# A change to a kernel

A Trainium2 kernel in raw Bass. Each change is traced through the code before it is run; then its result is given, and at the end why.

## The inputs

From the reference program:

~~~python
kernel_name = 'mk_flamingo_gated_d1_seqx_r2_8a8de3'
~~~

The reference program's inputs, by name, type and shape:

~~~text
x: float32 [8, 224, 2048]
ctx_1024: float32 [8, 750, 512]
mask_SxS2_ff0: float32 [224, 750]
g_xattn: float32 [1]
g_ffn: float32 [1]
L0_ffn_Wq: float32 [64, 2048]
L0_ffn_Wr: float32 [48, 64]
L0_ffn_aux_keys: float32 [512, 64]
L0_ffn_aux_values: float32 [512, 2048]
L0_ffn_Wvd: float32 [128, 2048]
L0_ffn_Wvu: float32 [2048, 128]
L0_ffn_Wu1: float32 [512, 2048]
L0_ffn_bu1: float32 [512]
L0_ffn_Wu2: float32 [1, 512]
L0_ffn_bu2: float32 [1]
L0_ffn_gate_w1: float32 []
L0_ffn_gate_bias: float32 []
L0_ffn_log_rel: float32 [512]
~~~

## The kernel

This version passes the check below. Parts that the changes do not touch are left out, as marked.

~~~python
from contextlib import ExitStack
import concourse.bass as bass
from concourse import mybir
ALU = mybir.AluOpType
ACT = mybir.ActivationFunctionType
AX = mybir.AxisListType
F32 = mybir.dt.float32
BF16 = mybir.dt.bfloat16
BATCH, SEQ, HID = 8, 224, 2048
CTX, CDIM = 750, 512
HEADS, KV = 32, 8
REP = HEADS // KV
D = HID // HEADS
GW = REP * D
TOP = 128
REST = SEQ - TOP
QUAD = TOP // REP
NB = REST // QUAD
NCH = 6
CW = 768
LAST = CTX - 5 * 128
MAIN = 512
HALF = 64
GROUPS = BATCH * KV
PAIRS = GROUPS // 2
UNITS = REP + NB
NU = GROUPS * UNITS
NP = NU // 2
EPS = 1e-5
BOT, RDIM, NSLOT, TOPK, VB, F1 = 64, 48, 512, 8, 128, HID // 4
KC = HID // 128
ROWS = BATCH * SEQ
TILES = ROWS // 128
B_TILES = TILES - BATCH
TAU_LOW, TAU_HIGH, EARLY_EXIT = 0.5, 2.0, 0.05
STAGE_SLOTS = 3
LATE_STATS = {1: (4, 5), 2: (6, 7), 3: (8, 9), 4: (10, 11), 5: (12, 13)}
EARLY = 3
EARLY_AT = GROUPS - 1 - 4 * EARLY
SECOND = (4, 0, 1, 2, 3, 5, 6)
LOG_STEP = 6
Z_HALVED = 5
WVU_PIECES = range(4, 8)
FINISH = {8: (0, 1), 9: (2, 3), 10: (4, 5), 11: (6, 7), 12: (8, 9), 13: (10,), 14: (11, 12, 13)}
GATES = (range(0, 7), range(7, 9), range(9, 10), range(10, 11), range(11, 12), range(12, 13))
ONE_EXP_CAP = 80.0
EULER = 2.718281828459045
RING = 4
QUARTERED = 4
APART = 3
def high(ap):
    return ap.bitcast(BF16)[..., 1::2]
def chunk_rows(c):
    return LAST if c == NCH - 1 else 128
def flamingo_block(nc, x_top, x_rest, k_t, v_rows, mask, g_x, av_t, wvd_t, w1_t, wq_t, wr, wr_rows_in, keys_t, log_rel, rel, b1, w2, wvu_t,
                   scalars, spill, out):
    with ExitStack() as ctx:
        def sb(name, shape, dt=F32):
            return ctx.enter_context(nc.sbuf_tensor(name, shape, dt))
        def pb(name, shape):
            return ctx.enter_context(nc.psum_tensor(name, shape, F32))
        def sem(name):
            return ctx.enter_context(nc.semaphore(name))
        ident = sb("ident", [128, 128])
# ... lines 65 to 70 left out
        quad = sb("quad", [128, 128])
# ... lines 72 to 74 left out
        own_sum = sb("own_sum", [128, NB])
        ln_mv = sb("ln_mv", [128, 1 + NB, 2])
# ... lines 77 to 111 left out
        KEEP = BATCH * HID + KC * F1 + KC * F1 // 2 + 2 * KC * BOT + 2 * NSLOT
        SHARED = 23368
# ... lines 114 to 144 left out
        s_sb = carve("attention", [128, RING, CW])
        p_sb = carve("attention", [128, RING, CW])
# ... lines 147 to 168 left out
        v2 = carve("ffn", [128, 4, VB])
        w_rows = carve("ffn", [128, NSLOT])
        b1_rows = carve("ffn", [128, F1])
        w2_rows = carve("ffn", [128, F1])
        w_t = carve("ffn", [128, 4, 128])
        z_cat = carve("ffn", [128, TILES, 2, 128], BF16)
        v2_hi = carve("ffn", [128, 4, VB], BF16)
        carve("ffn", [128, 8])
        q_aug = carve("ffn", [128, 128])
        q_cat = carve("ffn", [128, 128], BF16)
        rel_rows = carve("ffn", [128, NSLOT])
        q_tmp = carve("ffn", [128, BOT])
        q_rows = carve("ffn", [128, BOT])
        g_rows = carve("ffn", [128, F1])
        wvu = carve("ffn", [128, HID])
        psum = pb("psum", [128, 8, 512])
        flat_ps = psum[:, :, :].rearrange("p b n -> p (b n)")
        mix_ps = psum[:, 6:8, :]
        turned_ps = psum[:, 4:6, 0:CW // 2].rearrange("p h (c q) -> p h c q", q=HALF)
        def score_at(s):
            return 2 * 512 * s
        consts_set = sem("consts_set")
        ident_ready = sem("ident_ready")
        pads_zero = sem("pads_zero")
        gx_loaded = sem("gx_loaded")
        gx_tanh = sem("gx_tanh")
        mask_loaded = sem("mask_loaded")
        mask_rest_loaded = sem("mask_rest_loaded")
        quad_set = sem("quad_set")
        own_merged = sem("own_merged")
        own_averaged = sem("own_averaged")
        own_step = sem("own_step")
        own_spread = sem("own_spread")
        rest_joined = sem("rest_joined")
        rest_widened = sem("rest_widened")
        top_loaded = [sem(f"top_loaded{b}") for b in range(BATCH)]
        rest_loaded = [sem(f"rest_loaded{i}") for i in range(3)]
        top_summed = sem("top_summed")
        rest_summed = sem("rest_summed")
# ... lines 208 to 230 left out
        maxed = sem("maxed")
        exped = sem("exped")
        turned = sem("turned")
        evac_a = sem("evac_a")
# ... lines 235 to 309 left out
        def place(i):
            return divmod(i, UNITS)
        def unit(n):
            both, at = divmod(n, 2 * UNITS)
            return (2 * both, at) if at < UNITS else (2 * both + 1, SECOND[at - UNITS])
        FIRST_TURNS = (range(0, 2), range(2, 4), range(4, 7))
        FIRST_BANK = (1, 0, 1)
        def part_turns(part):
            return range(0, 4) if part == 0 else range(4, 7)
        def part_bank(part):
            return 1 - part
        def parts_split(both, part):
            return 2 * both + 2 + part
        ALL_PARTS = parts_split(PAIRS - 1, 1)
        def rows_of(t):
            return xa[:, t, :] if t < BATCH else x2b[:, t - BATCH, :]
        def finish_part(t, i):
            tiles = FINISH.get(t, ())
            if len(tiles) == 1:
                return (tiles[0], i // 2) if i % 2 == 0 else None
            return (tiles[i // 4], i % 4) if tiles else None
        ORDER = [u for t in sorted(FINISH) for u in FINISH[t]]
        def parts_before(u, n):
            return 4 * ORDER.index(u) + n
        TAIL = FINISH[TILES]
        TAIL_SEQ = (7, 0, 1, 3, 4, 5, 2, 7, 0, 1, 3, 4)
        TAIL_BANKS = {(u, n): TAIL_SEQ[4 * i + n] for i, u in enumerate(TAIL) for n in range(4)}
        def tail_user(u, n):
            at = 4 * TAIL.index(u) + n
            users = [k for k in range(at) if TAIL_SEQ[k] == TAIL_SEQ[at]]
            return users[-1] if users else None
        def aux_ps(u, n):
            return psum[:, TAIL_BANKS.get((u, n), 7), :]
        FIRST = -3
        def moves(g):
            return 64 * ((g - APART) // 2 + 1)
        @block.sync
        def _(sp):
            def load_rest(b):
                sp.dma_start(xb[:, b % 3], x_rest[b]).then_inc(rest_loaded[b % 3], 16)
            def load_top(b):
                sp.dma_start(xa[:, b, :], x_top[b]).then_inc(top_loaded[b], 16)
            def load_k(g):
                for part in range(2):
                    sp.dma_start(k_raw[D * part:D * part + D, g % 2, :], k_t[g]).then_inc(k_loaded[g % 2], 16)
            def load_k_apart(g):
                if g > APART:
                    sp.wait_ge(k_split, g)
                for part in range(2):
                    cols = slice(CTX // 2 * part, CTX // 2 * part + CTX // 2)
                    sp.dma_start(k_apart[D * part:D * part + D, :], k_t[g][:, cols]).then_inc(k_apart_loaded, 16)
            def move_k_lo(g):
                sp.wait_ge(k_split, g + 1)
                for part in range(2):
                    cols = slice(CTX // 2 * part, CTX // 2 * part + CTX // 2)
                    for s in range(2):
                        sp.dma_start(k_lo[D * s:D * s + D, g % 2, cols],
                                     k_apart_lo[D * part:D * part + D, 0:CTX // 2]).then_inc(k_lo_moved[g % 2], 16)
            def load_v(g):
                sp.dma_start(v_raw[:, g % 3, :, 0:D], v_rows[g].rearrange("p (c d) -> p c d", c=NCH)).then_inc(v_loaded[g % 3], 16)
            def gather_rest(b):
                sp.wait_ge(rest_summed, b + 1)
                for r in range(REP):
                    sp.dma_start(gathered[:, :, r, :], stats_rest[QUAD * r:QUAD * r + QUAD]).then_inc(rest_gathered, 16)
            def spread_rest(b):
                sp.wait_ge(rest_merged, b)
                for r in range(REP):
                    sp.dma_start(ln_mv[QUAD * r:QUAD * r + QUAD, 1:1 + NB, :], mv_rest[:]).then_inc(rest_spread, 16)
            def spill_rest(b, quads=range(REP)):
                sp.wait_ge(x_added, KV * (b + 1))
                for r in quads:
                    for j in range(NB):
                        at = b * REST + j * QUAD
                        sp.dma_start(spill[at:at + QUAD].rearrange("i (g r d) -> i g r d", g=KV, r=REP)[:, :, r, :],
                                     xb[QUAD * r:QUAD * r + QUAD, b % 3, j].rearrange("i (g d) -> i g d", g=KV)).then_inc(spilled[b % 3], 16)
# ... lines 385 to 396 left out
            def load_small():
                for dst, src in ((wr_t[:, :], wr), (wr_rows[:, :], wr_rows_in), (scal, scalars), (keys_raw[0:BOT, :], keys_t), (keys_raw[BOT:128, :], keys_t)):
                    sp.dma_start(dst[:], src).then_inc(small_loaded, 16)
                sp.wait_ge(pads_set, 1)
                sp.dma_start(rk_aug[BOT:BOT + 1, :], log_rel).then_inc(rel_loaded, 16)
            def load_w1(i):
                sp.dma_start(w1_raw[:, 4 * i:4 * i + 4, :], w1_t[i]).then_inc(w1_loaded[i], 16)
# ... lines 404 to 442 left out
            def load_piece(i):
                slot = i % STAGE_SLOTS
                sp.dma_start(av_stage[:, slot], av_t[i]).then_inc(v2_loaded[slot], 16)
                sp.dma_start(wvd_stage[:, slot], wvd_t[i]).then_inc(v2_loaded[slot], 16)
            for b in (BATCH - 2, BATCH - 3):
                sp.wait_ge(spilled[b % 3], 16 * REP * NB * (b // 3 + 1))
            sp.wait_ge(scored, NU)
            sp.dma_start(wvu, wvu_t).then_inc(wvu_loaded, 16)
            sp.dma_start(b1_rows, b1).then_inc(rows_loaded, 16)
# ... lines 452 to 473 left out
        def _(pool):
            pool.memset(ident[:, :], 0.0).then_inc(consts_set, 1)
            pool.wait_ge(consts_set, 1)
            pool.affine_select(out=ident[:, :], in_=ident[:, :], compare_op=ALU.not_equal, fill=1.0,
# ... lines 478 to 485 left out
            pool.wait_ge(consts_set, 2)
            pool.memset(quad[:, :], 0.0).then_inc(quad_set, 1)
            for q in range(REP):
                pool.wait_ge(quad_set, q + 1)
# ... lines 490 to 492 left out
            def root(i, cols):
                if i == 0:
                    pool.wait_ge(top_merged, 1)
                elif i == 1:
                    pool.wait_ge(rest_joined, 1)
                else:
                    pool.wait_ge(rest_spread, 16 * REP * (i - 1))
                    pool.wait_ge(top_merged, i)
                pool.tensor_scalar(ln_ve[:, cols], ln_mv[:, cols, 1], EPS, float(D), ALU.add, ALU.mult).then_inc(ln_ve_done, 1)
            def factors(i, cols):
                pool.wait_ge(ln_ve_done, i + 1)
# ... lines 504 to 511 left out
                pool.wait_ge(ln_scale_done, 2 * i + 1)
                pool.tensor_tensor(ln_neg[:, cols], ln_mv[:, cols, 0], ln_scale[:, cols], ALU.mult).then_inc(ln_scale_done, 1)
                pool.wait_ge(ln_scale_done, 2 * i + 2)
                pool.tensor_tensor(ln_bias[:, cols], ln_neg[:, cols], ln_minus[:, cols], ALU.mult).then_inc(ln_done, 1)
            def split_k(g):
                if g < APART:
                    pool.wait_ge(k_loaded[g % 2], 32 * (g // 2 + 1))
                    if g >= 2:
                        pool.wait_ge(scored, UNITS * (g - 1) + (g + 1) % 2)
                    pool.tensor_tensor(k_lo[:, g % 2, :], k_raw[:, g % 2, :], high(k_raw[:, g % 2, :]), ALU.subtract).then_inc(k_split, 1)
                    return
                pool.wait_ge(k_apart_loaded, 32 * (g - APART + 1))
                if g > APART:
                    pool.wait_ge(k_lo_moved[(g - 1) % 2], moves(g - 1))
                pool.tensor_tensor(k_apart_lo[:, 0:CTX // 2], k_apart[:, :], high(k_apart[:, :]), ALU.subtract).then_inc(k_split, 1)
            def split_v(g):
                pool.wait_ge(v_loaded[g % 3], 16 * (g // 3 + 1))
                if g >= 2:
                    pool.wait_ge(valued, UNITS * (g - 1))
                pool.tensor_tensor(v_lo[:, g % 2], v_raw[:, g % 3, :, 0:D], high(v_raw[:, g % 3, :, 0:D]), ALU.subtract).then_inc(v_split, 1)
            steps = [0]
            def small(ins):
                steps[0] += 1
                ins.then_inc(small_step, 1)
                pool.wait_ge(small_step, steps[0])
            def root2(first, last):
                cols = slice(first, last)
                pool.wait_ge(mv2_done, last)
                small(pool.tensor_tensor(ga[:, cols], mv_all[:, cols, 1], eps_col[:, cols], ALU.add))
                pool.tensor_tensor(rstd_all[:, cols], ga[:, cols], half_col[:, cols], ALU.pow).then_inc(rstd2_done, last - first)
# ... lines 542 to 553 left out
            for i in range(FIRST, NP):
                both, p = place(i)
                j = i + 1
                if 0 <= j < NP:
                    pool.wait_ge(evac_a, 2 * j + 2)
                    if j >= 2:
                        pool.wait_ge(valued, 2 * (j - 1))
                    slots = slice(2 * j % RING, 2 * j % RING + 2)
                    pool.tensor_tensor(p_lo[:, slots, :], p_sb[:, slots, :], high(p_sb[:, slots, :]), ALU.subtract).then_inc(p_split, 1)
                if i == -3:
                    split_k(1)
# ... lines 565 to 603 left out
            def split_w(t):
                pool.wait_ge(w_t_ready, t + 1)
                if t > Z_HALVED:
                    pool.wait_ge(z_summed, t)
                pool.tensor_tensor(w_lo, w_t, high(w_t), ALU.subtract).then_inc(w_split, 1)
# ... lines 609 to 637 left out
            def sigmoid(cols):
                small(pool.tensor_scalar(gb[:, cols], ga[:, cols], ONE_EXP_CAP, None, ALU.min))
                small(pool.tensor_tensor(ga[:, cols], euler[:, cols], gb[:, cols], ALU.pow))
                small(pool.tensor_scalar(gb[:, cols], ga[:, cols], 1.0, None, ALU.add))
                small(pool.tensor_tensor(ga[:, cols], gb[:, cols], minus_one[:, cols], ALU.pow))
# ... lines 643 to 664 left out
            def column(i):
                return last_col[:, i:i + 1]
# ... lines 667 to 673 left out
            small(pool.tensor_scalar(column(1), column(2), 2.5 / (TAU_HIGH - TAU_LOW), norm_var[:, u:u + 1], ALU.mult, ALU.add))
            pool.tensor_scalar(column(3), column(1), 0.0, 1.0, ALU.max, ALU.min).then_inc(last_clipped, 1)
            pool.wait_ge(last_exped, 2)
            small(pool.tensor_scalar(column(5), column(4), 3.0e38, 1.0, ALU.min, ALU.add))
# ... lines 678 to 682 left out
        def _(act):
# ... lines 684 to 686 left out
            def norm_top(pair):
                b, at = pair // 4, pair % 4 * 2 * GW
                act.wait_ge(ln_done, b + 2 if b else 1)
                act.activation(xn_top[:, pair % 2, :], xa[:, b, at:at + 2 * GW], ACT.Identity, bias=ln_bias[:, 0:1],
                               scale=ln_scale[:, 0:1]).then_inc(top_normed, 1)
            def norm_rest(b, j):
                act.wait_ge(ln_done, b + 2)
                act.activation(xn_rest[:, :, j, :], xb[:, b % 3, j, :].rearrange("p (g d) -> p g d", g=KV), ACT.Identity, bias=ln_bias[:, 1 + j:2 + j],
                               scale=ln_scale[:, 1 + j:2 + j]).then_inc(rest_normed, 1)
            def round_h(t, j):
                act.wait_ge(h_turned, 4 * t + j + 1)
                if t >= 1:
                    act.wait_ge(w1_quarter, 4 * (t - 1) + j + 1)
                act.activation(h_hi[:, j], psum[:, j % 2, :].rearrange("p (k n) -> p k n", k=4), ACT.Copy).then_inc(h_hi_done, 1)
            def round_first(i):
                turns = FIRST_TURNS[i]
                act.wait_ge(q_turned, i + 1)
                act.activation(q_hi[:, turns[0]:turns[-1] + 1, :],
                               mix_ps[:, FIRST_BANK[i], 0:128 * len(turns)].rearrange("p (t n) -> p t n", n=128),
                               ACT.Copy).then_inc(q_hi_done, 1)
            def copy_unit(n):
                act.wait_ge(turned, n + 1)
                if n >= RING and n % 2 == 0:
                    act.wait_ge(p_split, n // 2 - 1)
                act.activation(p_sb[:, n % RING, :].rearrange("p (c h q) -> p h c q", h=2, q=HALF), turned_ps, ACT.Copy).then_inc(evac_a, 1)
            def exp_unit(n):
                act.wait_ge(maxed, n + 1)
                act.activation(s_sb[:, n % RING, 0:CTX], s_sb[:, n % RING, 0:CTX], ACT.Exp, bias=neg_max[:, n % 4, :],
                               scale=-1.0).then_inc(exped, 1)
            norm_top(0)
            round_first(0)
            for i in range(FIRST, NP):
                both, p = place(i)
                for s in range(2):
                    if 0 <= i + 1 < NP:
                        copy_unit(2 * (i + 1) + s)
                    if 0 <= i + 2 < NP:
                        exp_unit(2 * (i + 2) + s)
                if i in (-2, -1):
                    round_first(i + 3)
                if both >= 0 and p == 6 and both + 2 < PAIRS:
                    norm_top(both + 2)
                later = both // 4 + 1
# ... lines 730 to 735 left out
                if both == 1 and p == 0:
                    act.wait_ge(small_loaded, 80)
                    act.activation(tanh_gf[:, :], scal[:, 0:1], ACT.Tanh).then_inc(gf_tanh, 1)
                    act.activation(keys_hi[:, :], keys_raw, ACT.Copy, scale=float(BOT) ** -0.5).then_inc(keys_hi_done, 1)
                if both == 8 and p == 3:
                    act.wait_ge(weights_loaded, 16)
                    act.activation(wq_cat[:, :, 0:BOT], wq_raw, ACT.Copy).then_inc(wq_hi_done, 1)
                if i == NP - 2:
                    round_h(0, 0)
                    round_h(0, 1)
            def base(u):
                act.wait_ge(base_ready, 1)
                act.activation(rows_of(u), rows_of(u), ACT.Identity, bias=base_bias[:, u:u + 1],
                               scale=base_scale[:, u:u + 1]).then_inc(base_done, 1)
            def query_lo(t):
                act.wait_ge(query_quarter, 4 * t + 4)
                if t >= 1:
                    act.wait_ge(q_joined, t)
                act.activation(q_tmp, psum[:, 3, BOT:2 * BOT], ACT.Copy).then_inc(q_half, 1)
            def store_quarter(u, n):
                act.wait_ge(y_added, parts_before(u, n + 1))
                act.dma_start(out[u, :, 512 * n:512 * n + 512], rows_of(u)[:, 512 * n:512 * n + 512]).then_inc(out_stored, 16)
            def query_hi(t):
                act.wait_ge(q_ready, t + 1)
                if t >= 1:
                    act.wait_ge(routed, t)
                act.activation(q_cat[0:BOT, :], q_aug[0:BOT, :], ACT.Copy).then_inc(q_cat_hi, 1)
            def gelu(t):
                act.wait_ge(preact_done, t + 1)
                act.activation(g_rows, g_rows, ACT.Gelu_apprx_tanh).then_inc(gelu_done, 1)
            def weigh(t):
                act.wait_ge(selected, t + 1)
                act.activation(w_rows, w_rows, ACT.Exp, bias=neg_top[:, :], scale=-1.0, accum_out=wsum_all[:, t:t + 1]).then_inc(weighed, 1)
            def copy_w(t):
                act.wait_ge(w_turned, t + 1)
                act.activation(w_t, psum[:, 6, :].rearrange("p (m n) -> p m n", m=4), ACT.Copy).then_inc(w_t_ready, 1)
            def round_z(t):
                act.wait_ge(z_summed, t + 1)
                act.activation(z_cat[:, t, 0, :], psum[:, 6, 0:128], ACT.Copy).then_inc(z_ready, 1)
            round_h(0, 2)
            round_h(0, 3)
            act.wait_ge(rk_summed, 1)
            act.wait_ge(spilled[(BATCH - 3) % 3], 16 * REP * NB * ((BATCH - 3) // 3 + 1))
            act.activation(g_rows[0:RDIM, :], psum[0:RDIM, 5, :], ACT.Copy, scale=float(RDIM) ** -0.5).then_inc(rk_ready, 1)
            round_h(1, 0)
            act.wait_ge(route_summed, 1)
            act.activation(rk_aug[0:BOT, :], psum[0:BOT, 4, :], ACT.Copy).then_inc(tables_ready, 1)
            round_h(1, 1)
            round_h(1, 2)
            query_lo(0)
            query_hi(0)
            for t in range(1, TILES):
                if t + 1 <= TILES:
                    round_h(t, 3)
                if t == 1:
                    act.wait_ge(v2_piece, KC // 2)
                    act.activation(v2, psum[:, 6, :].rearrange("p (m n) -> p m n", m=4), ACT.Copy).then_inc(v2_ready, 1)
                if t == 1:
                    weigh(0)
# ... lines 795 to 828 left out
        def _(pe):
            pe.wait_ge(ident_ready, 1)
            def turn_first(i):
                pe.wait_ge(top_normed, 1)
                if i == 1:
                    pe.wait_ge(rest_first, NB)
                if i == 2:
                    pe.wait_ge(q_split, 1)
                turn_rows(0, FIRST_TURNS[i], FIRST_BANK[i])
            def turn_q(both, part):
                if both == 1:
                    pe.wait_ge(top_second, 1)
                    pe.wait_ge(rest_widened, NB)
                    pe.wait_ge(q_split, 3)
                else:
                    pe.wait_ge(top_normed, both)
                if both >= 4:
                    pe.wait_ge(rest_normed, NB * (both // 4))
                if 2 * (both - 1) + part >= 1:
                    pe.wait_ge(x_added, 2 * (both - 1) + part)
                turn_rows(both, part_turns(part), part_bank(part))
            def turn_rows(both, turns, bank):
                g = 2 * both % KV
                rest = xn_rest[:, g:g + 2, :, :].rearrange("p g j d -> p (g j d)")
                for i, p in enumerate(turns):
                    if p < 2:
                        src = xn_top[:, both % 2, p * 128:p * 128 + 128]
                    elif p in (4, 5):
                        src = xn_top[:, both % 2, (p - 2) * 128:(p - 2) * 128 + 128]
                    else:
                        at = 128 * (2, 3, 6).index(p)
                        src = rest[:, at:at + 128]
                    mm = pe.transpose(mix_ps[:, bank, i * 128:(i + 1) * 128], src, ident[:, :])
                mm.then_inc(q_turned, 1)
            def score_pair(j):
                both, p = place(j)
                groups = [unit(2 * j + s)[0] for s in range(2)]
                if p in (0, 3):
                    g = groups[1]
                    if g < APART:
                        pe.wait_ge(k_split, g + 1)
                    else:
                        pe.wait_ge(k_loaded[g % 2], 32 * (g // 2 + 1))
                        pe.wait_ge(k_lo_moved[g % 2], moves(g))
                if both == 0:
                    pe.wait_ge(q_split, 1 if p < 2 else 2 if p < 4 else 3)
                else:
                    pe.wait_ge(q_split, parts_split(both, 0 if p < 4 else 1))
                if j >= 1:
                    pe.wait_ge(maxed, 2 * j)
                for cols in (slice(0, MAIN), slice(MAIN, CTX)):
                    for term in range(3):
                        for s in range(2):
                            rows = slice(HALF * s, HALF * s + HALF)
                            u = groups[s] % 2
                            q = q_lo if term == 1 else q_hi
                            kk = k_lo[rows, u, cols] if term == 2 else high(k_raw[rows, u, cols])
                            mm = pe.matmul(flat_ps[:, score_at(s) + cols.start:score_at(s) + cols.stop], q[rows, p, :], kk,
                                           start=(term == 0), stop=(term == 2))
                mm.then_inc(scored, 2)
            def turn_unit(n):
                pe.wait_ge(exped, n + 1)
                if n == 0:
                    pe.wait_ge(pads_zero, 1)
                if n >= 1:
                    pe.wait_ge(evac_a, n)
                for c in range(NCH):
                    for h in range(2):
                        rows = slice(HALF * h, HALF * h + HALF)
                        mm = pe.transpose(psum[:, 4 + h, c * HALF:(c + 1) * HALF], s_sb[rows, n % RING, c * 128:(c + 1) * 128], ident[rows, rows])
                mm.then_inc(turned, 1)
            def value_high(j):
                for s in range(2):
                    n = 2 * j + s
                    g, m = unit(n)
                    u = g % 2
                    if n % UNITS == 0:
                        pe.wait_ge(v_split, g + 1)
                        if g >= 2:
                            pe.wait_ge(x_added, g - 1)
                        pe.wait_ge(q_split, min(g + 3, ALL_PARTS) if g else 2)
                    pe.wait_ge(evac_a, n + 1)
                    at = m * (D + 1)
                    o = mix_ps[:, u, at:at + D + 1]
                    fresh = s == 0 or n % UNITS == 0
                    for c in range(NCH):
                        rows = chunk_rows(c)
                        hi = high(p_sb[0:rows, n % RING, c * 128:(c + 1) * 128])
                        pe.matmul(o, hi, high(v_raw[0:rows, g % 3, c, :]), start=(fresh and c == 0), stop=False, skip_group_check=True)
                        pe.matmul(o[:, 0:D], hi, v_lo[0:rows, u, c, :], start=False, stop=False, skip_group_check=True)
            def value_low(j):
                pe.wait_ge(p_split, j + 1)
                for s in range(2):
                    n = 2 * j + s
                    g, m = unit(n)
                    at = m * (D + 1)
                    for c in range(NCH):
                        rows = chunk_rows(c)
                        lo = p_lo[0:rows, n % RING, c * 128:(c + 1) * 128]
                        mm = pe.matmul(mix_ps[:, g % 2, at:at + D + 1], lo, high(v_raw[0:rows, g % 3, c, :]), start=False, stop=(c == NCH - 1),
                                       skip_group_check=True)
                    mm.then_inc(valued, 1)
            def turn_h(t, j):
                pe.wait_ge(h_staged, 4 * t + j + 1)
                if t == 0 and j == 0:
                    pe.wait_ge(maxed, NU)
                if t >= 1 or j >= 2:
                    pe.wait_ge(h_split, 4 * t + j - 1)
                for k in range(4):
                    mm = pe.transpose(psum[:, j % 2, k * 128:(k + 1) * 128], h_rows[:, j % 2, k * 128:(k + 1) * 128], ident[:, :])
                mm.then_inc(h_turned, 1)
            def sum_wide(t, j, halves=range(2)):
                if 0 in halves:
                    pe.wait_ge(h_split, 4 * t + j + 1)
                    if t == 0:
                        pe.wait_ge(w1_split, 4 * j + 4)
                    if j == 0 and t >= 1:
                        pe.wait_ge(preact_done, t)
                for kk in range(2 * halves[0], 2 * halves[-1] + 2):
                    k = 4 * j + kk
                    for n, (h, w) in enumerate(((h_hi, high(w1_raw[:, k, :])), (h_hi, w1_lo[:, k, :]), (h_lo, high(w1_raw[:, k, :])))):
                        mm = pe.matmul(psum[:, 2, :], h[:, j, kk, :], w, start=(k == 0 and n == 0), stop=(k == KC - 1 and n == 2))
                if 1 in halves:
                    mm.then_inc(w1_quarter, 1)
            def sum_query(t, j):
                pe.wait_ge(h_split, 4 * t + j + 1)
                if t == 0 and j == 0:
                    pe.wait_ge(wq_split, 2)
                    pe.wait_ge(evac_a, NU)
                if j == 0 and t >= 1:
                    pe.wait_ge(q_ready, t)
                for kk in range(4):
                    k = 4 * j + kk
                    pe.matmul(psum[:, 3, 0:2 * BOT], h_hi[:, j, kk, :], wq_cat[:, k, :], start=(k == 0), stop=False, skip_group_check=True)
                    mm = pe.matmul(psum[:, 3, 0:BOT], h_lo[:, j, kk, :], wq_cat[:, k, 0:BOT], start=False, stop=(k == KC - 1),
                                   skip_group_check=True)
                mm.then_inc(query_quarter, 1)
            turn_first(0)
            pe.wait_ge(quad_set, 1 + REP)
            pe.wait_ge(own_merged, 1)
            pe.matmul(psum[:, 5, 0:NB], quad[:, :], own_mv[:, :, 0], start=True, stop=True).then_inc(own_averaged, 1)
            for i in range(FIRST, NP + 1):
                both, p = place(i)
                if 0 <= i + 1 < NP:
                    turn_unit(2 * (i + 1))
                if 0 <= i + 3 < NP:
                    score_pair(i + 3)
                if 0 <= i + 1 < NP:
                    turn_unit(2 * (i + 1) + 1)
                if i == -3:
                    pe.wait_ge(own_step, 3)
                    pe.matmul(psum[:, 4, 0:NB], quad[:, :], own_sum[:, :], start=True, stop=True).then_inc(own_spread, 1)
                if i >= 1:
                    value_low(i - 1)
                if 0 <= i < NP:
                    value_high(i)
                if i == NP - 2:
                    turn_h(0, 0)
                    turn_h(0, 1)
                if i == NP - 1:
                    sum_wide(0, 0)
                if i in (-2, -1):
                    turn_first(i + 3)
                if 0 <= both and both + 1 < PAIRS:
                    if p == 2:
                        turn_q(both + 1, 0)
                    if p == 6:
                        turn_q(both + 1, 1)
            def sum_v2(pieces):
                for i in pieces:
                    pe.wait_ge(v2_loaded[i % STAGE_SLOTS], 32 * (1 + i // STAGE_SLOTS))
                    for kk in range(2):
                        for m in range(4):
                            mm = pe.matmul(psum[:, 6, m * 128:(m + 1) * 128], av_stage[:, i % STAGE_SLOTS, kk, m * 128:(m + 1) * 128],
                                           wvd_stage[:, i % STAGE_SLOTS, kk, :], start=(i == 0 and kk == 0 and m == 0),
                                           stop=(i == KC // 2 - 1 and kk == 1), skip_group_check=True)
                    mm.then_inc(v2_piece, 1)
            def aux_part(t, i):
                part = finish_part(t, i)
                if part is None:
                    return
                u, n = part
                if ORDER.index(u) == 0 and n == 0:
# ... lines 1012 to 1030 left out
                for first, (z, w) in enumerate(((0, high(wvu[:, cols])), (0, wvu_lo[:, cols]), (1, high(wvu[:, cols])))):
                    mm = pe.matmul(aux_ps(u, n), z_cat[:, u, z, :], w, start=(first == 0), stop=(first == 2))
                mm.then_inc(aux_summed, 1)
            def turn_w(t):
                pe.wait_ge(weighed, t + 1)
                if t == 0:
                    pe.wait_ge(v2_ready, 1)
                if t >= 1:
                    pe.wait_ge(z_split, t)
                for m in range(4):
                    mm = pe.transpose(psum[:, 6, m * 128:(m + 1) * 128], w_rows[:, m * 128:(m + 1) * 128], ident[:, :])
                mm.then_inc(w_turned, 1)
            def sum_z(t):
                if t < Z_HALVED:
# ... lines 1045 to 1047 left out
                else:
# ... lines 1049 to 1051 left out
                    for m in range(4):
                        for n, (v, w) in enumerate(((v2_hi[:, m, :], high(w_t[:, m, :])), (v2_hi[:, m, :], w_lo[:, m, :]),
                                                    (v2_lo[:, m, :], high(w_t[:, m, :])))):
                            mm = pe.matmul(psum[:, 6, 0:128], v, w, start=(m == 0 and n == 0), stop=(m == 3 and n == 2))
                mm.then_inc(z_summed, 1)
            def turn_query(t):
                pe.wait_ge(q_joined, t + 1)
                pe.transpose(psum[0:BOT, 3, 128:256], q_rows, ident[:, :]).then_inc(query_turned, 1)
            def route(t):
                pe.wait_ge(q_ready, t + 1)
# ... lines 1062 to 1070 left out
                pe.matmul(psum[:, 5, :], q_cat, keys_hi[:, :], start=True, stop=False)
                pe.matmul(psum[:, 5, :], q_cat, keys_lo[:, :], start=False, stop=True).then_inc(routed, 1)
            turn_h(0, 2)
            turn_h(0, 3)
            sum_query(0, 0)
            pe.wait_ge(small_loaded, 80)
            pe.matmul(psum[0:RDIM, 5, :], wr_t[:, :], keys_raw[0:BOT, :], start=True, stop=True).then_inc(rk_summed, 1)
            sum_wide(0, 1)
            sum_query(0, 1)
            turn_h(1, 0)
            pe.wait_ge(rk_ready, 1)
            pe.matmul(psum[0:BOT, 4, :], wr_rows[:, :], g_rows[0:RDIM, :], start=True, stop=True).then_inc(route_summed, 1)
            pe.wait_ge(x_added, GROUPS)
            sum_v2(range(0, 2))
# ... lines 1085 to 1096 left out
            for t in range(1, TILES):
# ... lines 1098 to 1123 left out
                if t == LOG_STEP:
                    pe.wait_ge(log_summed, 1)
                    pe.matmul(psum[:, 7, 0:1], ones[:, :], log_sum[:, 0:1], start=True, stop=True).then_inc(mean_summed, 1)
                sum_wide(t, 3, range(0, 1))
                aux_part(t, 6)
# ... lines 1129 to 1139 left out
        def _(dve):
            dve.memset(s_sb[:, :, CTX:CW], 0.0).then_inc(pads_zero, 1)
            dve.memset(v_raw[:, :, :, D:D + 1], 1.0)
            dve.memset(rk_aug[:, :], 0.0).then_inc(pads_set, 1)
            def top_stats(b, c):
                if c == 0:
                    dve.wait_ge(top_loaded[b], 16)
                ins = dve.bn_stats(stats_top[:, c, :], xa[:, b, 512 * c:512 * c + 512])
                if c == 3:
                    ins.then_inc(top_summed, 1)
            def rest_stats(b, j):
                if j == 0:
                    dve.wait_ge(rest_loaded[b % 3], 16 * (b // 3 + 1))
                ins = dve.bn_stats(stats_rest[:, j, :], xb[:, b % 3, j, :])
                if j == NB - 1:
                    ins.then_inc(rest_summed, 1)
            def merge_top(b):
                dve.wait_ge(top_summed, b + 1)
                dve.bn_aggr(ln_mv[:, 0, :], stats_top[:, :, :]).then_inc(top_merged, 1)
            def merge_rest(b):
                dve.wait_ge(rest_gathered, 16 * REP * b)
                for j in range(NB):
                    ins = dve.bn_aggr(mv_rest[:, j, :], gathered[:, j, :, :])
                ins.then_inc(rest_merged, 1)
            def low_q(turns, bank):
                cols = slice(turns[0], turns[-1] + 1)
                dve.tensor_tensor(q_lo[:, cols, :], mix_ps[:, bank, 0:128 * len(turns)].rearrange("p (t n) -> p t n", n=128),
                                  q_hi[:, cols, :], ALU.subtract).then_inc(q_split, 1)
            def split_first(i):
                dve.wait_ge(q_hi_done, i + 1)
                low_q(FIRST_TURNS[i], FIRST_BANK[i])
            def split_q(both, part):
                turns, bank = part_turns(part), part_bank(part)
                dve.wait_ge(q_turned, parts_split(both, part))
                dve.tensor_copy(q_hi[:, turns[0]:turns[-1] + 1, :],
                                mix_ps[:, bank, 0:128 * len(turns)].rearrange("p (t n) -> p t n", n=128)).then_inc(q_hi_own, 1)
                dve.wait_ge(q_hi_own, 2 * (both - 1) + part + 1)
                low_q(turns, bank)
            for c in range(4):
                top_stats(0, c)
            merge_top(0)
            for j in range(NB):
                rest_stats(0, j)
            dve.wait_ge(rest_summed, 1)
            for j in range(NB):
                ins = dve.bn_aggr(own_mv[:, j, :], stats_rest[:, j, :])
            ins.then_inc(own_merged, 1)
            split_first(0)
            dve.wait_ge(own_averaged, 1)
            dve.tensor_tensor(own_dev[:, :], own_mv[:, :, 0], psum[:, 5, 0:NB], ALU.subtract).then_inc(own_step, 1)
            dve.wait_ge(own_step, 1)
            dve.tensor_tensor(own_sq[:, :], own_dev[:, :], own_dev[:, :], ALU.mult).then_inc(own_step, 1)
            dve.wait_ge(own_step, 2)
            dve.tensor_tensor(own_sum[:, :], own_sq[:, :], own_mv[:, :, 1], ALU.add).then_inc(own_step, 1)
            dve.tensor_copy(ln_mv[:, 1:1 + NB, 0], psum[:, 5, 0:NB])
            dve.wait_ge(own_spread, 1)
            dve.tensor_copy(ln_mv[:, 1:1 + NB, 1], psum[:, 4, 0:NB]).then_inc(rest_joined, 1)
            dve.wait_ge(mask_loaded, 16)
            dve.wait_ge(gx_tanh, 1)
            def add_part(g, units):
                b, slot = g // KV, g % KV
                o = mix_ps[:, g % 2, 0:UNITS * (D + 1)].rearrange("p (m e) -> p m e", m=UNITS)
                if units[0] == 0:
                    dve.wait_ge(valued, UNITS * (g + 1))
                    inverse = mix_ps[:, g % 2, 512 - UNITS:512]
                    dve.reciprocal(inverse, o[:, :, D]).then_inc(den_done, 1)
                    dve.wait_ge(den_done, 2 * g + 1)
                    dve.tensor_scalar(r_den[:, :], inverse, tanh_gx[:, 0:1], None, ALU.mult).then_inc(den_done, 1)
                    dve.wait_ge(den_done, 2 * g + 2)
                for m in units:
                    if m < REP:
                        xs = xa[:, b, slot * GW + m * D:slot * GW + m * D + D]
                    else:
                        xs = xb[:, b % 3, m - REP, slot * D:slot * D + D]
                    ins = dve.scalar_tensor_tensor(xs, o[:, m, 0:D], r_den[:, m:m + 1], xs, ALU.mult, ALU.add)
                if units[-1] == UNITS - 1:
                    ins.then_inc(x_added, 1)
            def stats_of(t):
                if t >= BATCH:
                    dve.wait_ge(x2_loaded[t - BATCH], 16)
                if t >= 1:
                    dve.wait_ge(mv2_done, t)
                for c in range(4):
                    bank_stats(t, c)
                merge2(t)
            def bank_stats(t, c):
                ins = dve.bn_stats(bn2[:, c, :], rows_of(t)[:, 512 * c:512 * c + 512])
                if c == 3:
                    ins.then_inc(bn2_done, 1)
            def merge2(t):
                dve.wait_ge(bn2_done, t + 1)
                dve.bn_aggr(mv_all[:, t, :], bn2[:, :, :]).then_inc(mv2_done, 1)
            def stage_h(t, j):
                rows = rows_of(t)
                if j == 0:
                    dve.wait_ge(rstd2_done, t + 1)
                if t >= 1 or j >= 2:
                    dve.wait_ge(h_turned, 4 * t + j - 1)
                dve.tensor_scalar(h_rows[:, j % 2, :], rows[:, 512 * j:512 * j + 512], mv_all[:, t, 0:1], rstd_all[:, t:t + 1],
                                  ALU.subtract, ALU.mult).then_inc(h_staged, 1)
# ... lines 1240 to 1252 left out
            def early_stats(window):
                u, c = divmod(window - EARLY_AT, 4)
                if c == 0:
                    dve.wait_ge(x_added, KV * (u + 1))
                    if u >= 1:
                        dve.wait_ge(mv2_done, u)
                bank_stats(u, c)
                if c == 3:
                    merge2(u)
            def split_h(t, j):
                dve.wait_ge(h_hi_done, 4 * t + j + 1)
                dve.tensor_tensor(h_lo[:, j], psum[:, j % 2, :].rearrange("p (k n) -> p k n", k=4), h_hi[:, j],
                                  ALU.subtract).then_inc(h_split, 1)
            for i in range(FIRST, NP + 1):
                both, p = place(i)
                if i + 3 < NP:
                    for s in range(2):
# ... lines 1270 to 1274 left out
                        if s == 1 and n >= RING:
                            dve.wait_ge(turned, n - RING + 1)
                        dve.tensor_tensor_reduce(s_sb[:, n % RING, 0:CTX], flat_ps[:, score_at(s):score_at(s) + CTX],
                                                 mask_sb[:, max(m - REP + 1, 0), :],
                                                 -1.0, 3.4e38, ALU.add, ALU.min, neg_max[:, n % 4, :]).then_inc(maxed, 1)
                if i in (-2, -1):
                    split_first(i + 3)
# ... lines 1282 to 1319 left out
            def dot(t):
                dve.wait_ge(gelu_done, t + 1)
                dve.tensor_tensor_reduce(g_rows, g_rows, w2_rows, 1.0, 0.0, ALU.mult, ALU.add, learned[:, t:t + 1]).then_inc(dotted, 1)
            def select(t, between=None):
# ... lines 1324 to 1338 left out
                dve.wait_ge(logits_done, t + 1)
                dve.tensor_tensor_reduce(w_rows, psum[:, 5, :], w_rows, -1.0, 3.4e38, ALU.add, ALU.min, neg_top[:, :]).then_inc(selected, 1)
            def preact(t):
                if t == 0:
                    dve.wait_ge(rows_loaded, 32)
                dve.wait_ge(w1_quarter, 4 * t + 4)
                if t >= 1:
                    dve.wait_ge(dotted, t)
                dve.tensor_tensor(g_rows, psum[:, 2, :], b1_rows, ALU.add).then_inc(preact_done, 1)
            def join_query(t):
                dve.wait_ge(q_half, t + 1)
                if t >= 1:
                    dve.wait_ge(query_turned, t)
                dve.tensor_tensor(q_rows, psum[:, 3, 0:BOT], q_tmp, ALU.add).then_inc(q_joined, 1)
            def place_query(t):
                dve.wait_ge(query_turned, t + 1)
                if t >= 1:
                    dve.wait_ge(routed, t)
                dve.tensor_copy(q_aug[0:BOT, :], psum[0:BOT, 3, 128:256]).then_inc(q_ready, 1)
            def split_query(t):
                dve.wait_ge(q_cat_hi, t + 1)
                dve.tensor_tensor(q_cat[BOT:128, :], q_aug[0:BOT, :], q_cat[0:BOT, :], ALU.subtract).then_inc(q_cat_done, 1)
            def finish(t, i):
                part = finish_part(t, i)
                if part is None:
                    return
                u, n = part
                if n == 0:
                    dve.wait_ge(base_done, ORDER.index(u) + 1)
                    if u < TILES - 1:
                        dve.wait_ge(gate_ready, u + 1)
                dve.wait_ge(aux_summed, parts_before(u, n) + 1)
                rows = rows_of(u)[:, 512 * n:512 * n + 512]
                dve.scalar_tensor_tensor(rows, aux_ps(u, n), aux_scale[:, u:u + 1], rows, ALU.mult, ALU.add).then_inc(y_added, 1)
            def split_z(t):
                dve.wait_ge(z_ready, t + 1)
                dve.tensor_tensor(z_cat[:, t, 1, :], psum[:, 6, 0:128], z_cat[:, t, 0, :], ALU.subtract).then_inc(z_split, 1)
            def late_stats(t, i):
                if t not in LATE_STATS:
                    return
                u, c = LATE_STATS[t][i // 4], i % 4
                if c == 0:
                    if u >= BATCH:
                        dve.wait_ge(x2_loaded[u - BATCH], 16)
                    dve.wait_ge(mv2_done, u)
                bank_stats(u, c)
                if c == 3:
                    merge2(u)
# ... lines 1387 to 1458 left out
_OUT = (BATCH, SEQ, HID)
def kernel(**inputs):
# ... lines 1461 to 1494 left out
    for name, v in laid.items():
        v = _np.ascontiguousarray(v)
        arrays[f"in_{name}"] = v
        args.append(nc.dram_tensor(f"in_{name}", v.shape, _mybir.dt.from_np(v.dtype), kind="ExternalInput").ap())
    spill = nc.dram_tensor("spill", (BATCH * REST, HID), F32, kind="Internal").ap()
    o = nc.dram_tensor("out_0", (TILES, 128, HID), F32, kind="ExternalOutput").ap()
# ... lines 1501 to 1507 left out
~~~

## The check

Each version is built for the chip and then run in the instruction-level simulator with its race detector on. The run must end, and the outputs must be finite and agree with the reference within bounds. A version can fail by a data race, a semaphore race, a deadlock, NaN or inf, wrong values, a read of memory that it has not written, or a refusal by the build. The simulator fills memory that was never written with NaN and refuses most reads of bytes that still belong to an earlier tile.

## Change 1, to the kernel above

~~~diff
--- before.py
+++ after.py
@@ -184,9 +184,11 @@
         psum = pb("psum", [128, 8, 512])
         flat_ps = psum[:, :, :].rearrange("p b n -> p (b n)")
         mix_ps = psum[:, 6:8, :]
-        turned_ps = psum[:, 4:6, 0:CW // 2].rearrange("p h (c q) -> p h c q", q=HALF)
+        EARLY_TURNS = 4
+        turn_side = flat_ps[:, 0:2 * 3 * 512].rearrange("p (h n) -> p h n", h=2)
+        turned_ps = [turn_side[:, :, at:at + CW // 2].rearrange("p h (c q) -> p h c q", q=HALF) for at in (CW + CW // 2, CW)]
         def score_at(s):
-            return 2 * 512 * s
+            return 3 * 512 * s
         consts_set = sem("consts_set")
         ident_ready = sem("ident_ready")
         pads_zero = sem("pads_zero")
@@ -708,7 +710,7 @@
                 act.wait_ge(turned, n + 1)
                 if n >= RING and n % 2 == 0:
                     act.wait_ge(p_split, n // 2 - 1)
-                act.activation(p_sb[:, n % RING, :].rearrange("p (c h q) -> p h c q", h=2, q=HALF), turned_ps, ACT.Copy).then_inc(evac_a, 1)
+                act.activation(p_sb[:, n % RING, :].rearrange("p (c h q) -> p h c q", h=2, q=HALF), turned_ps[n % 2], ACT.Copy).then_inc(evac_a, 1)
             def exp_unit(n):
                 act.wait_ge(maxed, n + 1)
                 act.activation(s_sb[:, n % RING, 0:CTX], s_sb[:, n % RING, 0:CTX], ACT.Exp, bias=neg_max[:, n % 4, :],
@@ -886,17 +888,26 @@
                             mm = pe.matmul(flat_ps[:, score_at(s) + cols.start:score_at(s) + cols.stop], q[rows, p, :], kk,
                                            start=(term == 0), stop=(term == 2))
                 mm.then_inc(scored, 2)
-            def turn_unit(n):
+            def turn_chunks(n, chunks):
+                for c in chunks:
+                    for h in range(2):
+                        rows = slice(HALF * h, HALF * h + HALF)
+                        mm = pe.transpose(turned_ps[n % 2][:, h, c, :], s_sb[rows, n % RING, c * 128:(c + 1) * 128], ident[rows, rows])
+                return mm
+            def turn_first_unit(n):
                 pe.wait_ge(exped, n + 1)
                 if n == 0:
                     pe.wait_ge(pads_zero, 1)
                 if n >= 1:
                     pe.wait_ge(evac_a, n)
-                for c in range(NCH):
-                    for h in range(2):
-                        rows = slice(HALF * h, HALF * h + HALF)
-                        mm = pe.transpose(psum[:, 4 + h, c * HALF:(c + 1) * HALF], s_sb[rows, n % RING, c * 128:(c + 1) * 128], ident[rows, rows])
-                mm.then_inc(turned, 1)
+                turn_chunks(n, range(NCH)).then_inc(turned, 1)
+            def turn_early(n):
+                pe.wait_ge(exped, n + 1)
+                pe.wait_ge(maxed, min(n + 5, NU))
+                turn_chunks(n, range(EARLY_TURNS))
+            def turn_late(n):
+                pe.wait_ge(evac_a, n)
+                turn_chunks(n, range(EARLY_TURNS, NCH)).then_inc(turned, 1)
             def value_high(j):
                 for s in range(2):
                     n = 2 * j + s
@@ -932,6 +943,8 @@
                 pe.wait_ge(h_staged, 4 * t + j + 1)
                 if t == 0 and j == 0:
                     pe.wait_ge(maxed, NU)
+                if t == 0 and j == 1:
+                    pe.wait_ge(evac_a, NU)
                 if t >= 1 or j >= 2:
                     pe.wait_ge(h_split, 4 * t + j - 1)
                 for k in range(4):
@@ -970,14 +983,15 @@
             for i in range(FIRST, NP + 1):
                 both, p = place(i)
                 if 0 <= i + 1 < NP:
-                    turn_unit(2 * (i + 1))
+                    turn_first_unit(2 * (i + 1))
+                    turn_early(2 * (i + 1) + 1)
                 if 0 <= i + 3 < NP:
                     score_pair(i + 3)
                 if 0 <= i + 1 < NP:
-                    turn_unit(2 * (i + 1) + 1)
+                    turn_late(2 * (i + 1) + 1)
                 if i == -3:
                     pe.wait_ge(own_step, 3)
-                    pe.matmul(psum[:, 4, 0:NB], quad[:, :], own_sum[:, :], start=True, stop=True).then_inc(own_spread, 1)
+                    pe.matmul(psum[:, 2, 0:NB], quad[:, :], own_sum[:, :], start=True, stop=True).then_inc(own_spread, 1)
                 if i >= 1:
                     value_low(i - 1)
                 if 0 <= i < NP:
@@ -1193,7 +1207,7 @@
             dve.tensor_tensor(own_sum[:, :], own_sq[:, :], own_mv[:, :, 1], ALU.add).then_inc(own_step, 1)
             dve.tensor_copy(ln_mv[:, 1:1 + NB, 0], psum[:, 5, 0:NB])
             dve.wait_ge(own_spread, 1)
-            dve.tensor_copy(ln_mv[:, 1:1 + NB, 1], psum[:, 4, 0:NB]).then_inc(rest_joined, 1)
+            dve.tensor_copy(ln_mv[:, 1:1 + NB, 1], psum[:, 2, 0:NB]).then_inc(rest_joined, 1)
             dve.wait_ge(mask_loaded, 16)
             dve.wait_ge(gx_tanh, 1)
             def add_part(g, units):
~~~

### Trace

1. The hunks in order:
 - PSUM map: `turned_ps` becomes a list of two views of `flat_ps[:, 0:3072]`, `EARLY_TURNS = 4` is new, and `score_at(s)` moves from 1024·s to 1536·s.
 - `copy_unit`: ACT reads `turned_ps[n % 2]`.
 - `turn_unit` is split into `turn_chunks`, `turn_first_unit`, `turn_early` and `turn_late`, with waits on `exped`, `maxed`, `evac_a` and `pads_zero`, and increments of `turned`.
 - `turn_h`: an added `evac_a` wait of NU at (0, 1).
 - PE main loop: the turns are reordered around `score_pair`, and the `own_spread` matmul goes to bank 2.
 - DVE: the read of that matmul goes to bank 2.

2. The new map, in fp32 columns, 512 to a bank.
 - Scores: s=0 takes 0..749 (banks 0, 1). s=1 takes 1536..2285 (banks 3, 4). The `cols` slices begin at 1536 and 2048, so each matmul stays within one bank.
 - Even units, `at` = 1152: h=0 takes 1152..1535 (bank 2, columns 128..511); h=1 takes 2688..3071 (bank 5, columns 128..511).
 - Odd units, `at` = 768: chunks 0..3 take 768..1023 (bank 1) and 2304..2559 (bank 4); chunks 4, 5 take 1024..1151 (bank 2) and 2560..2687 (bank 5).
 - Do the odd chunks overlap the scores? The scores end at 749 and 2285, below 768 and 2304, so the bytes are disjoint. Each transpose is 64 columns wide and starts on a multiple of 64, so none crosses a bank.

3. Do different row tiles of PE meet in one bank? Rows 0:64 (h=0, s=0) write banks 0, 1, 2 only. Rows 64:128 write banks 3, 4, 5 only. The slices `rows = slice(HALF * h, HALF * h + HALF)` and the factor `3 * 512 * s` keep them apart.

4. Can an early transpose clear the `has_written` bits of an open score group? The Trainium skill's PSUM page says a first matmul clears its whole bank over the quadrants it writes. The score groups of banks 1 and 4 open at `term == 0` and close at `term == 2` inside one `score_pair` call, and no transpose is issued between. PE matmuls complete in program order by the TensorE page, so no open group is hit.

5. The waits of the new turns, for the first trips. UNITS = 4 + 3 = 7, NU = 64·7 = 448, NP = 224, FIRST = -3.
 - i = -3: `0 <= i + 1` is false, so no turn. `score_pair(0)` runs; `scored` reaches 2. The `own_spread` matmul follows.
 - i = -2: no turn. `score_pair(1)` waits `maxed` ≥ 2; `scored` reaches 4. `turn_first(1)` follows.
 - i = -1: `turn_first_unit(0)` waits `exped` ≥ 1 and `pads_zero` ≥ 1, then increments `turned`. Next is `turn_early(1)`: `exped` ≥ 2, then `pe.wait_ge(maxed, min(n + 5, NU))` with n = 1, so `maxed` ≥ 6.

6. Who can bring `maxed` to 6 by then? The printed increment is the DVE `tensor_tensor_reduce(...).then_inc(maxed, 1)`, one per unit, two per pair. Six increments require pairs 0, 1 and 2. The third pair reads the scores of `score_pair(2)` at `flat_ps[:, score_at(s):...]`. On PE, `score_pair(i + 3)` with i = -1 stands after `turn_early(2 * (i + 1) + 1)` in the same trip. PE is therefore waiting for the reduction of scores that it issues only after that wait.

7. Might DVE count the third pair without its scores? Lines 1270 to 1274, at the head of that loop, are left out, so the exact wait is unseen. Reading a pair's scores needs an order after the PE write, and the printed counter for it is `mm.then_inc(scored, 2)`; `scored` stands at 4 while PE is held. If DVE did not wait, it would read bank 0 and 1 columns holding pair 1's scores, with `maxed` counted wrongly, a fault too. The reading consistent with a kernel that passes is that DVE holds at unit 4 with `maxed` = 4.

8. Is it only the start-up? In general n = 2i + 3, so the wait asks for 2i + 8, which is pairs 0 to i + 3. The pair before it on PE is i + 2, which supplies 2i + 6. A middle trip i = 100 asks for 208 when PE has issued scores for only 206. The last trip with turns, i = NP - 2 = 222, asks for min(452, 448) = 448, which the completed pairs supply. Trips -1 to 220 each ask for two too many; the trip at i = -1 is met first.

9. Can another engine release it? ACT at i = -2 performs `copy_unit`s only for i + 1 ≥ 0, so none; its `exp_unit(0)` and `exp_unit(1)` wait `maxed` 1 and 2, which arrive. At i = -1 ACT copies unit 0, then `exp_unit(2)`, then `copy_unit(1)` waits `turned` ≥ 2, which needs `turn_late(1)`, again behind the held wait. ACT stops as well. No printed line of Pool or SP increments `maxed`. The cycle PE → DVE (`scored`) → PE (`maxed`) is closed.

10. The remaining places, briefly. `own_spread` in bank 2: the first even turn, in banks 2 and 5, waits `exped` ≥ 1, which follows `maxed` ≥ 1, placed on DVE after the `rest_joined` copy and both bank-5 reads. The move also avoids bank 4, which now holds pair 0's scores.

11. `turn_h(0, 1)` writes bank 1, where the last odd unit sits; `evac_a` ≥ NU covers it, and `turn_late(447)` precedes it on PE in trip 222, so that wait is satisfiable. `sum_wide(0, 0)` in bank 2 comes later on PE.

12. ACT against DVE: `copy_unit` of an odd unit 2i + 3 reads banks 1 and 4 while DVE may reduce pair i + 3 from the same banks. The PSUM page counts read against read by ScalarE and VectorE as a collision on the chip. No printed wait orders the two, so a bank conflict is possible in the steady state. Would it come first? The first such odd copy is unit 1, which needs `turned` = 2, and that is beyond the hold at i = -1, so it is never reached.

13. Weighing: the `maxed` wait of `turn_early` at i = -1 asks for 6 when at most 4 can be reached, on every schedule; the ACT/DVE bank sharing is only possible, and later. The forecast is a hang with PE held at `turn_early(1)`, the unseen head of the DVE loop being the only reservation.

Verdict before the run: it deadlocks (chance of passing: 3 in 100).

### Result

The version deadlocked.

~~~text
DeadlockException: Deadlock detected!
simulate(): machine quiescent with 34 timeline(s) still parked — deadlock:
  core 0 I-1213: parked on SemWait { wait: SyncWait { sync_type: semaphore, id: 159, ant_name: Some("evac_a"), wait_mode: sem_ge_imm, wait_value: Some(2), wait_reg: None }, receive_overhead_ns: 35 }
  core 0 I-26679: parked on SemWait { wait: SyncWait { sync_type: semaphore, id: 155, ant_name: Some("scored"), wait_mode: sem_ge_imm, wait_value: Some(6), wait_reg: None }, receive_overhead_ns: 7 }
  core 0 I-2751: parked on SemWait { wait: SyncWait { sync_type: semaphore, id: 158, ant_name: Some("turned"), wait_mode: sem_ge_imm, wait_value: Some(2), wait_reg: None }, receive_overhead_ns: 8 }
[cut]
~~~

## Trying a fix

Steps 5 to 8 found it. `scored` at 6 (likely DVE), `turned` at 2 (ACT) and `evac_a` at 2 (Pool) all lie behind `turn_early(1)`; its own `maxed` line is presumably cut. The wait should cover only pair i + 2, already issued: `n + 3`.

~~~diff
--- before.py
+++ after.py
@@ -904,5 +904,5 @@
             def turn_early(n):
                 pe.wait_ge(exped, n + 1)
-                pe.wait_ge(maxed, min(n + 5, NU))
+                pe.wait_ge(maxed, min(n + 3, NU))
                 turn_chunks(n, range(EARLY_TURNS))
             def turn_late(n):
~~~

With n = 2i + 3 the wait asks for 2i + 6, the same count that `score_pair(i + 3)` already needs, so PE gains no new dependency there. It still keeps the early transposes in banks 1 and 4 behind the reductions of pair i + 2. The cap still serves trips 221 and 222. The remaining risk is the read-read bank sharing of ACT and DVE from step 12, which orders no bytes, and the left-out lines. Chance of passing: 88 in 100.

The patched version failed with a data race.

~~~text
PsumBankConflict: PSUM bank conflict (core 0): Activation READ(psum) and the earlier DVE READ(psum) both use PSUM bank 1, partitions 0-31, and nothing orders them: the earlier instruction is DVE instruction #30 and engine Activation is only synchronized with DVE instructions through #29. Two engines may not access one 2048-byte PSUM bank within the same 32-partition quadrant at the same time, reads included and whether or not their bytes overlap (here partitions 0-127 on DVE and 0-127 on Activation): the bank is one single-ported RAM per partition and the hardware does not arbitrate. On trn2 the NEFF runs to completion and NRT reports TRAINIUM_NC_ERROR_TYPE_PSUM_COLLISION (NRT_EXEC_COMPLETED_WITH_ERR, code 1004), a colliding read can return corrupted data and a colliding Activation or DVE write is mostly dropped; measured for every pairing of a PE write, an Activation read or write and a DVE read or write in one block, clean across quadrants and across banks. Order the two with a semaphore wait, or put them on different banks. (neuron-cc's scheduler fences such pairs, in a pass conco
~~~

### A second try, on top of the first

The first cause was right but its patch fell short: the deadlock is gone, and the bank sharing of step 12 now shows. Activation and DVE both read PSUM bank 1, unordered with DVE instruction #30, likely the second-slot or first-slot reduction of a pair. An odd `copy_unit(n)`, n = 2i + 3, reads `turned_ps[1]` in banks 1 and 4. `score_pair(i + 3)` has already released the reduction of banks 0, 1, that of banks 3, 4 is released by `turned` at 2i + 4 like the copy itself, and `turned` orders neither of them before the copy. The new `turned_ps` and `score_at` set this off. ACT has to wait for pair i + 3, thus `maxed` at 2i + 8 = n + 5, capped at NU. Pair i + 4 is scored only after `evac_a` passes n + 1. Even copies use banks 2 and 5, which no pair reduction reads.

~~~diff
--- before.py
+++ after.py
@@ -711,4 +711,6 @@
                 if n >= RING and n % 2 == 0:
                     act.wait_ge(p_split, n // 2 - 1)
+                if n % 2 == 1:
+                    act.wait_ge(maxed, min(n + 5, NU))
                 act.activation(p_sb[:, n % RING, :].rearrange("p (c h q) -> p h c q", h=2, q=HALF), turned_ps[n % 2], ACT.Copy).then_inc(evac_a, 1)
             def exp_unit(n):
~~~

The wait orders the odd copy after pair i + 3, and `evac_a` orders it before pair i + 4. The new risk is a cycle: the second reduction of pair i + 3 needs `turned` at 2i + 4, which `turn_late` supplies after the even copy only, and its scores are already issued. At the start `copy_unit(1)` needs pair 2, reduced before `split_first(2)`. Left-out DVE waits and further bank conflicts in the tail remain the doubt. Chance of passing: 84 in 100.

The patched version passed the check.

The run confirms that both faults are gone; the patched version was not run on a chip. The `n + 3` wait asks only for reductions whose scores PE has already issued, which removes the deadlock. The ACT wait orders each odd copy after the reductions of pair i + 3, which removes the conflict in banks 1 and 4. The patch gives up overlap of each odd copy with the reductions of pair i + 3. "The cap still serves trips 221 and 222" is wrong: trip 221 asks for exactly 448. "second-slot" cannot be bank 1, which holds s=0 scores only.

## Why change 1 failed

The rule comes from the code: PE takes its queue in order, so a wait must not need work issued behind it on PE. Before the change no `maxed` wait stood in the turns.

The second fault follows from the bank map. Before the change `turned_ps` lay in banks 4 and 5 and the scores in banks 0 to 3, so ACT's copies and DVE's reductions shared no bank. The count of n + 5 would also have kept the two apart in the new map, but it could not be met; lowered to n + 3, it leaves the reductions of pair i + 3 free to run beside the odd copy. By the Trainium skill's PSUM page, two engines may not use one bank and quadrant at once, reads included.

The order cannot go back onto PE ahead of `turn_late`: the reduction of unit 2i + 7 waits for `turned` at 2i + 4, which `turn_late` itself supplies. ACT's copy comes after that increment.

A chip would hang too (not run): the Trainium skill's page on debugging hangs names unsatisfiable semaphore waits as a cause.

The trace in hindsight. Right verdict; steps 5 and 6 decided it, and step 8's counts (208 against 206 at i = 100, trips -1 to 220) recount correctly.

Step 12 is false of the failing version: "No printed wait orders the two". The blocked wait, n + 5 = 2i + 8, demands the reduction of pair i + 3 before the odd unit 2i + 3 is turned, hence before its copy; pair i + 4 is scored only after `turn_first_unit(2i + 4)` has waited `evac_a` ≥ 2i + 4. The sharing became a fault only when the first try lowered the count, as its run showed. Step 13 repeats step 12 in calling it possible.

Step 7 rested on the left-out head of DVE's loop; the message's `scored` wait of 6 supports its reading.

Step 9 names one cycle. There is a second: the reduction of unit 2i + 7 also waits for `turned` at 2i + 4, from `turn_late`, behind the same wait. Issuing the scores earlier would therefore not have been enough.

To carry over. When a change moves a block ahead of another on one engine's queue and gives it a counted wait, recount for the first trip how many increments the work already issued can supply, and whether the missing ones need the block now behind the wait. Before lowering the count, list what else the wait kept apart, bank by bank.
